# Start-of-layer restructuring: first group's adjacency conversion on the Vector engine, mean row from summed activations, values and unpacking spread over the first group

A Trainium2 kernel in raw Bass, reviewed for correctness before it was run.

## The reference

~~~python
import numpy as np
import jax
import jax.numpy as jnp
def _softmax(x, axis=-1):
    return jax.nn.softmax(x, axis=axis)
def _gelu(x):
    return jax.nn.gelu(x, approximate=True)
def _silu(x):
    return jax.nn.silu(x)
def _sigmoid(x):
    return jax.nn.sigmoid(x)
def _layernorm(x, axis=-1, eps=1e-05):
    m = jnp.mean(x, axis=axis, keepdims=True)
    v = jnp.var(x, axis=axis, keepdims=True)
    return (x - m) / jnp.sqrt(v + eps)
def _scatter_add(tgt, idx, src, axis=0):
    return tgt.at[idx].add(src)
def _segment_sum(src, seg, n):
    return jax.ops.segment_sum(src, seg, n)
kernel_name = 'mk_adj_preln_d4_adj_r2_2b6bec'
def setup_inputs(seed: int=0):
    np.random.seed(seed)
    _w = jnp.asarray
    def _rec_inputs():
        import jax
        import jax.numpy as jnp
        _gk = jax.random.key(seed)
        x = -0.000929 + 1 * jax.random.normal(jax.random.fold_in(_gk, 1), (8192, 128), jnp.float32)
        _w = (1.0 + jnp.arange(8192, dtype=jnp.float32)) ** (-0.5)
        _w = _w / _w.mean()
        _pij = jnp.clip(0.000976562 * _w[:, None] * _w[None, :], 0.0, 1.0)
        _a = jax.random.uniform(jax.random.fold_in(_gk, 2), (8192, 8192)) < _pij
        adj = _a.astype(jnp.int32)
        return (x, adj)
    x, adj = _rec_inputs()
    def _L0_gnn_setup():
        import jax, jax.numpy as jnp
        import numpy as np
        ALPHA = 0.2
        NEG_BIG = -9000000000000000.0
        key = jax.random.key(seed)
        k1, k2, k3, k4 = jax.random.split(key, 4)
        N, F_IN, F_OUT = (4096, 128, 128)
        h = jax.random.normal(k1, (N, F_IN), dtype=jnp.float32)
        adj = jax.random.randint(k2, (N, N), 0, 2, dtype=jnp.int32)
        W = jax.random.normal(k3, (F_IN, F_OUT), dtype=jnp.float32) * (1.0 / np.sqrt(F_IN))
        a = jax.random.normal(k4, (2 * F_OUT, 1), dtype=jnp.float32) * (1.0 / np.sqrt(2 * F_OUT))
        return {'h': h, 'adj': adj, 'W': W, 'a': a}
    _L0_gnn_all = _L0_gnn_setup()
    _L0_gnn_in = {k: v for k, v in _L0_gnn_all.items() if k in ('W', 'a')}
    del _L0_gnn_all
    def _L1_gnn_setup():
        import jax, jax.numpy as jnp
        import numpy as np
        N = 4096
        D_IN = 128
        D_OUT = 128
        ALPHA = 0.2
        NEG = -9000000000000000.0
        key = jax.random.key(seed)
        k1, k2, k3, k4 = jax.random.split(key, 4)
        input = jax.random.normal(k1, (N, D_IN), dtype=jnp.float32)
        adj = jax.random.randint(k2, (N, N), 0, 2, dtype=jnp.int32)
        lim_w = 1.414 * np.sqrt(6.0 / (D_IN + D_OUT))
        W = jax.random.uniform(k3, (D_IN, D_OUT), jnp.float32, -lim_w, lim_w)
        lim_a = 1.414 * np.sqrt(6.0 / (2 * D_OUT + 1))
        a = jax.random.uniform(k4, (2 * D_OUT, 1), jnp.float32, -lim_a, lim_a)
        return {'input': input, 'adj': adj, 'W': W, 'a': a}
    _L1_gnn_all = _L1_gnn_setup()
    _L1_gnn_in = {k: v for k, v in _L1_gnn_all.items() if k in ('W', 'a')}
    del _L1_gnn_all
    def _L2_gnn_setup():
        import jax, jax.numpy as jnp
        import numpy as np
        N = 4096
        IN = 128
        OUT = 128
        THR = 0.0001
        ALPHA = 0.2
        NEG = -1000000000.0
        key = jax.random.key(seed)
        k1, k2, k3, k4 = jax.random.split(key, 4)
        inp = jax.random.normal(k1, (N, IN), jnp.float32)
        W = jax.random.normal(k2, (IN, OUT), jnp.float32) * (1.414 * np.sqrt(2.0 / (IN + OUT)))
        a = jax.random.normal(k3, (2 * OUT, 1), jnp.float32) * (1.414 * np.sqrt(2.0 / (2 * OUT + 1)))
        adj = jax.random.randint(k4, (N, N), 0, 2, jnp.int32)
        return {'input': inp, 'W': W, 'a': a, 'adj': adj, 'M': N}
    _L2_gnn_all = _L2_gnn_setup()
    _L2_gnn_in = {k: v for k, v in _L2_gnn_all.items() if k in ('W', 'a')}
    del _L2_gnn_all
    def _L3_gnn_setup():
        import jax, jax.numpy as jnp
        import numpy as np
        N = 4096
        IN_F = 128
        OUT_F = 128
        ALPHA = 0.2
        NEG_INF = -9000000000000000.0
        key = jax.random.key(seed)
        k1, k2, k3, k4 = jax.random.split(key, 4)
        h = jax.random.normal(k1, (N, IN_F), dtype=jnp.float32)
        adj = jax.random.randint(k2, (N, N), 0, 2, dtype=jnp.int32)
        W = jax.random.normal(k3, (IN_F, OUT_F), dtype=jnp.float32) * (1.0 / np.sqrt(IN_F))
        limit = 1.414 * np.sqrt(6.0 / (2 * OUT_F + 1))
        a = jax.random.uniform(k4, (2 * OUT_F, 1), dtype=jnp.float32, minval=-limit, maxval=limit)
        return {'h': h, 'adj': adj, 'W': W, 'a': a}
    _L3_gnn_all = _L3_gnn_setup()
    _L3_gnn_in = {k: v for k, v in _L3_gnn_all.items() if k in ('W', 'a')}
    del _L3_gnn_all
    return {'x': x, 'adj': adj, 'L0_gnn_W': _L0_gnn_in['W'], 'L0_gnn_a': _L0_gnn_in['a'], 'L1_gnn_W': _L1_gnn_in['W'], 'L1_gnn_a': _L1_gnn_in['a'], 'L2_gnn_W': _L2_gnn_in['W'], 'L2_gnn_a': _L2_gnn_in['a'], 'L3_gnn_W': _L3_gnn_in['W'], 'L3_gnn_a': _L3_gnn_in['a']}
def reference(x, adj, L0_gnn_W, L0_gnn_a, L1_gnn_W, L1_gnn_a, L2_gnn_W, L2_gnn_a, L3_gnn_W, L3_gnn_a):
    import jax
    import jax.numpy as jnp
    def _L0_gnn_ref(h, adj, W, a):
        import jax, jax.numpy as jnp
        import numpy as np
        ALPHA = 0.2
        NEG_BIG = -9000000000000000.0
        Wh = h @ W
        F_out = Wh.shape[1]
        a1 = a[:F_out, 0]
        a2 = a[F_out:, 0]
        e = (Wh @ a1)[:, None] + (Wh @ a2)[None, :]
        e = jnp.where(e >= 0, e, ALPHA * e)
        scores = jnp.where(adj > 0, e, NEG_BIG)
        attention = jax.nn.softmax(scores, axis=1)
        return attention @ Wh
    def _L1_gnn_ref(input, adj, W, a):
        import jax, jax.numpy as jnp
        import numpy as np
        N = 4096
        D_IN = 128
        D_OUT = 128
        ALPHA = 0.2
        NEG = -9000000000000000.0
        h = input @ W
        a1 = a[:D_OUT, 0]
        a2 = a[D_OUT:, 0]
        e = (h @ a1)[:, None] + (h @ a2)[None, :]
        e = jnp.where(e > 0, e, ALPHA * e)
        e = jnp.where(adj > 0, e, NEG)
        attention = jax.nn.softmax(e, axis=1)
        h_prime = attention @ h
        return jax.nn.elu(h_prime)
    def _L2_gnn_ref(input, W, a, adj, M):
        import jax, jax.numpy as jnp
        import numpy as np
        N = 4096
        IN = 128
        OUT = 128
        THR = 0.0001
        ALPHA = 0.2
        NEG = -1000000000.0
        h = input @ W
        a_src = a[:OUT, 0]
        a_dst = a[OUT:, 0]
        e = jax.nn.leaky_relu((h[:M] @ a_src)[:, None] + (h @ a_dst)[None, :], negative_slope=ALPHA)
        valid = (adj[:M] > 0) & (h.sum(axis=1) != 0)[None, :]
        att = jax.nn.softmax(jnp.where(valid, e, NEG), axis=1)
        att = jnp.where(valid, att, 0.0)
        L = valid.sum(axis=1).astype(h.dtype)
        top = att.max(axis=1)
        attention = jnp.where(att >= THR, att, 0.0) * L[:, None]
        attention = jnp.where((top > THR)[:, None], attention, 0.0)
        h_prime = attention @ h
        return jax.nn.elu(h[:M] + h_prime)
    def _L3_gnn_ref(h, adj, W, a):
        import jax, jax.numpy as jnp
        import numpy as np
        N = 4096
        IN_F = 128
        OUT_F = 128
        ALPHA = 0.2
        NEG_INF = -9000000000000000.0
        Wh = h @ W
        a1 = a[:OUT_F, 0]
        a2 = a[OUT_F:, 0]
        s1 = Wh @ a1
        s2 = Wh @ a2
        e = jax.nn.leaky_relu(s1[:, None] + s2[None, :], negative_slope=ALPHA)
        masked = jnp.where(adj > 0, e, NEG_INF)
        attention = jax.nn.softmax(masked, axis=1)
        h_prime = attention @ Wh
        return jax.nn.elu(h_prime)
    h = jnp.maximum(_layernorm(x, axis=-1), 0.0)
    x = x + _L0_gnn_ref(h, adj, L0_gnn_W, L0_gnn_a)
    h = jnp.maximum(_layernorm(x, axis=-1), 0.0)
    x = x + _L1_gnn_ref(h, adj, L1_gnn_W, L1_gnn_a)
    h = jnp.maximum(_layernorm(x, axis=-1), 0.0)
    x = x + _L2_gnn_ref(h, L2_gnn_W, L2_gnn_a, adj, 8192)
    h = jnp.maximum(_layernorm(x, axis=-1), 0.0)
    x = x + _L3_gnn_ref(h, adj, L3_gnn_W, L3_gnn_a)
    return x
_drawn_inputs = setup_inputs
def setup_inputs(seed=0):
    import zlib
    import numpy as np
    out = dict(_drawn_inputs(seed))
    spreads = {}
    factors = {'L3_gnn_a': 6.484}
    for name, (base, spread) in spreads.items():
        noise = np.random.default_rng([zlib.crc32(name.encode()), seed]).standard_normal(out[name].shape)
        drawn = base * np.exp(spread * noise) if base else spread * noise
        out[name] = jnp.asarray(drawn.astype(out[name].dtype))
    for name, factor in factors.items():
        out[name] = (out[name] * factor).astype(out[name].dtype)
    return out
~~~

## The kernel before

This version passed the check below.

Parts that the change does not touch are left out, as marked.

~~~python
from contextlib import ExitStack
import numpy as np
import concourse.bass as bass
from concourse import mybir
P = 128
F = 128
N = 8192
BLOCKS = 4
W = P * BLOCKS
GROUPS = N // W
KT = N // P
CHUNKS = 4
JC = KT // CHUNKS
WORDS = W // 16
RING = 8
AJ = 2
PIECES = KT // AJ
QP = PIECES // CHUNKS
ADJ_RING = 4
BIN_RING = 2
STEEP = 2.0 ** 20
VRING = 2
ONE = 0x4000
MASK_VALUE = 2.0
ALPHA = 0.2
EPS = 1e-5
THR = 1e-4
BIG = 2.0 ** 60
LN_SHIFT = 43
# ... lines 30 to 33 left out
ALU = mybir.AluOpType
ACT = mybir.ActivationFunctionType
AX = mybir.AxisListType
RMAX = bass.bass_isa.ReduceOp.max
SWEEPS = [(0, "full"), (1, "full"), (2, "counted"), (3, "full"), (2, "kept")]
REDO = 4
MAIN = range(4)
REPROJECT = 4
# ... lines 42 to 45 left out
class Group:
    def __init__(self, half, parity):
        self.half, self.parity = half, parity
        self.value = half * 2 + parity
def every_group(eng, body, tail):
    body(Group(0, 0), None, True)
    with eng.Fori(0, GROUPS // 2 - 1) as p:
# ... lines 53 to 55 left out
    tail(Group(GROUPS // 2 - 1, 1))
def every_quad(eng, body):
    body(0, False)
    with eng.Fori(1, CHUNKS - 1) as m:
# ... lines 60 to 76 left out
def build(nc, x, adj, ws, avs, out):
    x_rows = x.rearrange("(g q p) f -> g p q f", q=BLOCKS, p=P)
    out_rows = out.rearrange("(g q p) f -> g p q f", q=BLOCKS, p=P)
    xs = nc.dram_tensor("x_between_layers", (N, F), F32).ap()
    xs_rows = xs.rearrange("(g q p) f -> g p q f", q=BLOCKS, p=P)
    x3 = nc.dram_tensor("x_of_layer_3", (N, F), F32).ap()
    x3_rows = x3.rearrange("(g q p) f -> g p q f", q=BLOCKS, p=P)
    wh2 = nc.dram_tensor("wh_of_layer_2", (N, F), F32).ap()
    wh2_rows = wh2.rearrange("(g q p) f -> g p q f", q=BLOCKS, p=P)
    adj_pieces = adj.rearrange("(g q p) (k c) -> g k p q c", q=BLOCKS, p=P, c=AJ * P)
    with ExitStack() as ctx:
        def sb(name, shape, dt):
            return ctx.enter_context(nc.sbuf_tensor(name, shape, dt))
        def ps(name, shape):
            return ctx.enter_context(nc.psum_tensor(name, shape, F32))
        def sem(name):
            return ctx.enter_context(nc.semaphore(name))
        bits = sb("bits", [P, GROUPS, KT, WORDS], U16)
        vals = sb("vals", [P, KT, F + 1], F32)
        wh = sb("wh", [P, KT, F], F32)
        mask = sb("mask", [P, 2, JC, W], U16)
        q = sb("q", [P, RING, W], F32)
        rrow = sb("rrow", [P, 2, W], F32)
        taurow = sb("taurow", [P, W], F32)
        keep = sb("keep", [P, VRING, 2, W], BF16)
        diag = sb("diag", [P, BLOCKS, P], F32)
        xin = sb("xin", [P, BLOCKS, F], F32)
        xnew = sb("xnew", [P, BLOCKS, F], F32)
        e = sb("e", [P, BLOCKS, F], F32)
        hT = sb("hT", [P, BLOCKS, F], F32)
        w_sb = sb("w_sb", [P, 4, F + 2], F32)
        a_sb = sb("a_sb", [P, 4, 2], F32)
        ident = sb("ident", [P, P], F32)
        ones = sb("ones", [P, P], F32)
        nth = sb("nth", [P, P], F32)
        threshold = sb("threshold", [P, 1], F32)
        packer = sb("packer", [P, BLOCKS, WORDS], BF16)
        mean = sb("mean", [P, F], F32)
        s = sb("s", [P, 2, KT], F32)
        smax = sb("smax", [P, 1], F32)
        S = sb("S", [P, 1], F32)
        shift = sb("shift", [P, 2], F32)
        R = sb("R", [P, KT], F32)
        D = sb("D", [P, KT], F32)
# ... lines 121 to 182 left out
        tr_done = [sem(f"tr_done{k}") for k in range(5)]
        hT_ready = [sem(f"hT_ready{k}") for k in range(5)]
        wh_done = [sem(f"wh_done{k}") for k in range(5)]
        wh_ready = [sem(f"wh_ready{k}") for k in range(5)]
        ln_chain = [sem(f"ln_chain{k}") for k in range(5)]
        out_chain = [sem(f"out_chain{k}") for k in range(5)]
        rec_ready = [sem(f"rec_ready{k}") for k in range(4)]
        elu_neg = [sem(f"elu_neg{k}") for k in range(5)]
        elu_arg = [sem(f"elu_arg{k}") for k in range(5)]
        elu_exp = [sem(f"elu_exp{k}") for k in range(5)]
        x_new = [sem(f"x_new{k}") for k in range(5)]
        x_in = [[sem(f"x_in{k}_{b}") for b in range(2)] for k in range(6)]
        x_out = [[sem(f"x_out{k}_{b}") for b in range(2)] for k in range(4)]
        smax_ready = sem("smax_ready")
        S_ready = sem("S_ready")
        mean_done = sem("mean_done")
        shift_ready = sem("shift_ready")
        exps_ready = sem("exps_ready")
        vals_ready = sem("vals_ready")
        edge_chain = sem("edge_chain")
        log_arg = sem("log_arg")
        log_ready = sem("log_ready")
        redo_stored = sem("redo_stored")
        wh_rows_in = sem("wh_rows_in")
        redo_known = sem("redo_known")
        own = [0, 0, 0, 0, 1]
        groups_before = [k * GROUPS for k in MAIN] + [0]
        rows_of = [1, 1, 1, 1, 2]
        mean_index = {0: 0, 1: 1, 3: 2}
        CONSTS = 6 + 16
        block = ctx.enter_context(nc.Block())
        @block.sync
        def _(sp):
            for k in range(4):
                sp.dma_start(w_sb[:, k, 0:F], ws[k]).then_inc(weights_in, 16)
                for c in range(2):
                    sp.dma_start(a_sb[:, k, c:c + 1], avs[k][c * F:(c + 1) * F, :]).then_inc(weights_in, 16)
            def load_rows(k, src, g, to=xin):
                sp.dma_start(to[:, :, :], src[g.value]).then_inc(x_in[k][g.parity], 16)
            def load_piece(before, slot, g, k):
                if not isinstance(before, int) or before >= ADJ_RING:
                    sp.wait_ge(adj_binary, before + (1 - ADJ_RING))
                sp.dma_start(adj_int[:, slot, :, :], adj_pieces[g, k]).then_inc(adj_in[slot], 16)
            load_rows(5, x_rows, Group(0, 0))
            def first_loads(m, last):
                for n in range(4):
# ... lines 229 to 236 left out
            for k in range(4):
                src = [x_rows, xs_rows, xs_rows, x3_rows][k]
                dst = [xs_rows, xs_rows, x3_rows, out_rows][k]
                if k == 0:
                    sp.wait_ge(h_ready[0], GROUPS)
                load_rows(k, src, Group(0, 0))
                if k == 2:
                    sp.wait_ge(wh_ready[2], GROUPS)
                    sp.dma_start(wh2.rearrange("(t p) f -> p t f", p=P), wh[:, :, :])\
                        .then_inc(redo_stored, 16)
# ... lines 247 to 252 left out
                if k == 0:
# ... lines 254 to 263 left out
                    for b in range(2):
                        sp.wait_ge(x_out[k][b], 16 * (GROUPS // 2))
                    continue
                with sp.Fori(0, GROUPS // 2 - 1) as p:
# ... lines 268 to 273 left out
                for b in range(2):
                    sp.wait_ge(x_out[k][b], 16 * (GROUPS // 2))
                if k == 2:
                    sp.wait_ge(redo_known, 1)
                    groups = sp.value_load(redo_groups[0:1, 0:1], min_val=1, max_val=GROUPS)
                    with sp.Fori(0, groups) as p:
                        g = RedoGroup(p)
                        sp.wait_ge(redo_stored, g.value * 16 + 16)
                        load_rows(REDO, xs_rows, g)
                        sp.wait_ge(row_done[1], g.value * 2 + 2)
                        sp.dma_start(wh_rows[:, :, :], wh2_rows[g.value]).then_inc(wh_rows_in, 16)
                        sp.wait_ge(x_new[REDO], g.value + 1)
                        sp.dma_start(x3_rows[g.value], xnew[:, :, :]).then_inc(redo_stored, 16)
                    sp.wait_ge(redo_stored, groups * 16 + 16)
        @block.gpsimd
        def _(pool):
            nc.gpsimd.memset(ident[:, :], 0.0).then_inc(consts_ready, 1)
            nc.gpsimd.memset(packer[:, :, :], 0.0).then_inc(consts_ready, 1)
            nc.gpsimd.memset(ones[:, :], 1.0).then_inc(consts_ready, 1)
            nc.gpsimd.memset(nth[:, :], 1.0 / N).then_inc(consts_ready, 1)
            nc.gpsimd.memset(threshold[:, :], -STEEP / 2).then_inc(consts_ready, 1)
            pool.wait_ge(consts_ready, 5)
            nc.gpsimd.affine_select(out=ident[:, :], in_=ident[:, :], compare_op=ALU.not_equal, fill=1.0,
                                    base=0, pattern=[[-1, P]], channel_multiplier=1).then_inc(consts_ready, 1)
            step = 6
            for b in range(BLOCKS):
                for m in range(4):
                    nc.gpsimd.affine_select(out=packer[:, b, :], in_=packer[:, b, :], compare_op=ALU.not_equal,
                                            fill=float(2 ** (4 * b + m)), base=-WORDS * m,
                                            pattern=[[-1, WORDS]], channel_multiplier=1).then_inc(consts_ready, 1)
                    step += 1
                    pool.wait_ge(consts_ready, step)
            for k, to in enumerate([S[:, :], S[:, :], S[:, :], found[:, 0:1], found[:, 1:2], S[:, :]]):
                pool.wait_ge(smax_ready, k + 1)
                nc.gpsimd.partition_all_reduce(to, smax[:, :], P, RMAX).then_inc(S_ready, 1)
        @block.vector
        def _(dve):
            edge = Chain(dve, edge_chain)
            LN_STEPS = 9
            def stats_of(k, xt, g):
# ... lines 314 to 325 left out
            def scales_of(k, g):
# ... lines 327 to 334 left out
                assert ln.n == LN_STEPS - 4
                nc.vector.scalar_tensor_tensor(nm[:, :], mean2[:, :], -0.5, rs[:, :], ALU.mult, ALU.mult)\
                    .then_inc(norm_ready[k], 1)
            dve.wait_ge(consts_ready, CONSTS)
            def first_stats(g):
                dve.wait_ge(x_in[5][g.parity], g.half * 16 + 16)
                stats_of(0, [xin, xnew][g.parity][:, :, :], g)
            first_stats(Group(0, 0))
            def first_scales(g, before, more):
                if before:
                    dve.wait_ge(h_ready[0], g.value)
                scales_of(0, g)
                if more:
                    first_stats(after(g))
            every_group(dve, first_scales, lambda g: None)
            def start_of_layer(k):
                dve.wait_ge(wh_ready[k], GROUPS)
                nc.vector.tensor_reduce(smax[:, :], s[:, 1, :], AX.X, ALU.max).then_inc(smax_ready, 1)
                if k == 2:
                    edge(nc.vector.tensor_reduce(t1[:, :], wh[:, :, :], AX.X, ALU.add))
                    edge(nc.vector.tensor_scalar(valid[:, :], t1[:, :], 0.0, None, ALU.not_equal))
                    edge(nc.vector.tensor_copy(validb[:, :], valid[:, :]))
                    nc.vector.tensor_scalar(sbig[:, :], s[:, 1, :], BIG, None, ALU.mult)
                    edge(nc.vector.tensor_copy(s1_of_2[:, :], s[:, 0, :]))
                dve.wait_ge(S_ready, k + 1 if k < 3 else 6)
                first = nc.vector.tensor_scalar(shift[:, 0:1], S[:, :], ALPHA - 1.0, None, ALU.mult)
                if k == 0:
                    first.then_inc(acc_free[0], 1)
                nc.vector.tensor_scalar(shift[:, 1:2], S[:, :], -ALPHA, None, ALU.mult)
                nc.vector.tensor_scalar(t2[:, :], s[:, 0, :], S[:, 0:1], 0.0, ALU.add, ALU.max)\
                    .then_inc(shift_ready, 1)
                dve.wait_ge(exps_ready, k + 1)
                if k == 2:
                    edge(nc.vector.tensor_tensor(D[:, :], D[:, :], valid[:, :], ALU.mult))
                nc.vector.tensor_copy(vals[:, :, F], D[:, :])
                for c in range(CHUNKS):
                    t = slice(c * JC, (c + 1) * JC)
                    nc.vector.tensor_tensor(vals[:, t, 0:F], wh[:, t, :],
                                            D[:, t].rearrange("p (t o) -> p t o", o=1).broadcast_to([P, JC, F]),
                                            ALU.mult).then_inc(vals_ready, 1)
                if k != 2:
                    dve.wait_ge(mean_done, mean_index[k] + 1)
                    edge(nc.vector.tensor_copy(mean[:, :], ps_s[:, 128:128 + F]))
            def thresholds():
                nc.vector.tensor_reduce(least[:, 0:1], sbig[:, :], AX.X, ALU.min)
                for n in range(GROUPS):
                    last = nc.vector.memset(number[:, n * BLOCKS:(n + 1) * BLOCKS], float(n + 1))
                edge(last)
                nc.vector.tensor_scalar(smax[:, :], least[:, 0:1], -1.0 / BIG, None, ALU.mult).then_inc(smax_ready, 1)
                edge(nc.vector.tensor_scalar(t1[:, :], den[:, :], THR / MASK_VALUE * 2.0 ** LN_SHIFT,
                                             2.0 ** -60, ALU.mult, ALU.max))
                nc.vector.tensor_scalar(t2[:, :], s1_of_2[:, :], S[:, 0:1], None, ALU.add).then_inc(log_arg, 1)
                dve.wait_ge(log_ready, 1)
                edge(nc.vector.scalar_tensor_tensor(t2[:, :], t2[:, :], ALPHA, t2[:, :], ALU.mult, ALU.max))
                edge(nc.vector.scalar_tensor_tensor(t1[:, :], t1[:, :], -LN_SHIFT * float(np.log(2.0)), t2[:, :],
                                                    ALU.add, ALU.add))
                edge(nc.vector.scalar_tensor_tensor(t1[:, :], t1[:, :], 1.0 / ALPHA, t1[:, :], ALU.mult, ALU.min))
                edge(nc.vector.tensor_tensor(tau[:, :], t1[:, :], s1_of_2[:, :], ALU.subtract))
                dve.wait_ge(S_ready, 4)
                edge(nc.vector.tensor_scalar(least[:, 1:2], found[:, 0:1], -1.0, None, ALU.mult))
                edge(nc.vector.scalar_tensor_tensor(t1[:, :], tau[:, :], least[:, 1:2], number[:, :],
                                                    ALU.is_ge, ALU.mult))
                nc.vector.tensor_reduce(smax[:, :], t1[:, :], AX.X, ALU.max).then_inc(smax_ready, 1)
                dve.wait_ge(S_ready, 5)
                nc.vector.tensor_scalar(redo_groups[:, :], found[:, 1:2], 1.0, None, ALU.max)\
                    .then_inc(redo_known, 1)
                dve.wait_ge(redo_known, 1)
            def column(t, i):
                return t[:, i:i + 1]
            def chunk(sw, g, c, middle):
                kind = SWEEPS[sw][1]
                done = (g.value + groups_before[sw]) * KT + c * JC
                buf = 0 if sw == 0 else c % 2
                if sw == 0:
                    if not isinstance(done, int) or done > 0:
                        dve.wait_ge(q_ready[0], done)
                    dve.wait_ge(bits_ready, g.value * CHUNKS + (c + 1))
                if kind == "counted":
                    if not isinstance(done, int) or done >= 2 * JC:
                        dve.wait_ge(q_used[own[sw]], done - JC)
                for b in range(16):
                    op, amount = (ALU.logical_shift_left, 14 - b) if b <= 14 else (ALU.logical_shift_right, 1)
                    last = nc.vector.tensor_scalar(
                        mask[:, buf, :, b * WORDS:(b + 1) * WORDS],
                        bits[:, g.value, c * JC:(c + 1) * JC, :], amount, ONE, op, ALU.bitwise_and)
                last.then_inc(mask_ready[own[sw]], 1)
                dve.wait_ge(mask_ready[own[sw]], (g.value + groups_before[sw]) * CHUNKS + (c + 1))
                for j in range(JC):
                    if kind == "kept" and j % 2 == 0:
                        t = g.value * (KT // 2) + (c * JC + j) // 2
                        dve.wait_ge(keep_ready, t + 1)
                        pair = mask_bf[:, buf, j:j + 2, :]
                        nc.vector.tensor_tensor(pair, pair, keep[:, ((c * JC + j) // 2) % VRING, :, :], ALU.min)\
                            .then_inc(mask_kept, 1)
                        dve.wait_ge(mask_kept, t + 1)
                    tile = done + j
                    if (c * JC + j >= RING if sw == REDO else not isinstance(tile, int) or tile >= RING):
                        dve.wait_ge(q_used[own[sw]], tile + (1 - RING))
                    nc.vector.scalar_tensor_tensor(
                        q[:, j % RING, :], rrow[:, g.parity, :], column(R, c * JC + j), mask_bf[:, buf, j, :],
                        ALU.max, ALU.mult).then_inc(q_ready[own[sw]], 1)
                    if j == JC // 2 - 1:
                        middle()
            OUT_STEPS = {"full": 4, "counted": 5, "kept": 1}
            def scales_of_outputs(sw, g):
# ... lines 440 to 444 left out
                chain.at(g.value * OUT_STEPS[kind])
                dve.wait_ge(q_used[own[sw]], (g.value + (groups_before[sw] + 1)) * KT)
                dens = a[:, :, F:2 * (F + 1):F + 1]
                chain(nc.vector.tensor_copy(den4[:, :].rearrange("p (a b) -> p a b", a=2), dens))
# ... lines 449 to 459 left out
            def outputs(sw, g):
                k, kind = SWEEPS[sw]
                chain = Chain(dve, out_chain[sw])
                chain.at((g.value + 1) * OUT_STEPS[kind] - 1)
                dve.wait_ge(acc_free[own[sw]], g.value + (groups_before[sw] + (1 if sw == REDO else 2)))
                if kind == "full":
                    for b in range(BLOCKS):
# ... lines 467 to 478 left out
            def new_rows(sw, g):
# ... lines 480 to 482 left out
                if k == 0:
                    nc.vector.tensor_tensor(xn, xin[:, :, :], o[:, :, :], ALU.add).then_inc(x_new[sw], 1)
                else:
                    chain = Chain(dve, out_chain[sw])
# ... lines 487 to 495 left out
            def rows_scaled(sw, g):
                k, kind = SWEEPS[sw]
                if k < 3:
                    scales_of(next_projection(sw), g)
            def body(sw):
                def group(g, before, more):
                    n = rows_of[sw] * g.value + (groups_before[sw] + rows_of[sw])
                    dve.wait_ge(row_ready[own[sw]], n)
                    for c in range(CHUNKS):
                        def middle():
                            if before and c == 1:
                                outputs(sw, before)
                            if before and c == 2:
                                new_rows(sw, before)
                        chunk(sw, g, c, middle)
                        if before and c == 0:
                            scales_of_outputs(sw, before)
                        if before and c == 2:
                            rows_scaled(sw, before)
                return group
            def last_tail(sw):
                def tail(g):
                    scales_of_outputs(sw, g)
                    outputs(sw, g)
                    new_rows(sw, g)
                    rows_scaled(sw, g)
                return tail
            for sw in MAIN:
                start_of_layer(sw)
                every_group(dve, body(sw), last_tail(sw))
                if sw == 2:
                    thresholds()
                    with dve.Fori(0, dve.value_load(redo_groups[0:1, 0:1], min_val=1, max_val=GROUPS)) as p:
                        g = RedoGroup(p)
                        body(REDO)(g, None, False)
                        last_tail(REDO)(g)
                        dve.wait_ge(wh_ready[REPROJECT], g.value + 1)
        @block.tensor
        def _(pe):
            def transposes(k, g):
                pe.wait_ge(h_ready[k], g.value + 1)
                for b in range(BLOCKS):
                    last = nc.tensor.transpose(ps_tr[:, b * P:(b + 1) * P], h[:, b, :], ident[:, :])
                last.then_inc(tr_done[k], 1)
            def project(k, g):
                pe.wait_ge(hT_ready[k], g.value + 1)
                for b in range(BLOCKS):
                    last = nc.tensor.matmul(projected[:, b // 2, b % 2, :], hT[:, b, :], w_sb[:, layer_of(k), :],
                                            start=True, stop=True)
                last.then_inc(wh_done[k], 1)
            pe.wait_ge(weights_in, 16 * 12)
            pe.wait_ge(consts_ready, CONSTS)
            for k in range(4):
                last = nc.tensor.transpose(ps_tr[:, k * P:(k + 1) * P], w_sb[:, k, 0:F], ident[:, :])
            last.then_inc(wT_done, 1)
            pe.wait_ge(wT_copied, 1)
            for k in range(4):
                last = nc.tensor.matmul(ps_s[:, 2 * k:2 * k + 2], wT[:, k, :], a_sb[:, k, :], start=True, stop=True)
            last.then_inc(wa_done, 1)
            pe.wait_ge(wa_copied, 1)
            def pack(pieces_before, chunks_before, i, slot):
                if i == 0 and (not isinstance(chunks_before, int) or chunks_before > 0):
                    pe.wait_ge(bits_ready, chunks_before)
                pe.wait_ge(adj_binary, pieces_before + 1)
                for t in range(AJ):
                    at = (i * AJ + t) * WORDS
                    for b in range(BLOCKS):
                        last = nc.tensor.matmul(ps_pack[:, at:at + WORDS], adj_bf[:, slot, b, t * P:(t + 1) * P],
                                                packer[:, b, :], start=(b == 0), stop=(b == BLOCKS - 1))
                last.then_inc(adj_packed, 1)
            def first_rows(m, last):
                for n in range(4):
                    g = Group(m * 2 + n // 2, n % 2)
                    transposes(0, g)
                    for j in range(2):
                        pack(m * QP + (2 * n + j), m, 2 * n + j, j)
                    project(0, g)
            every_quad(pe, first_rows)
            def spread(sw, g, n):
                if n < rows_of[sw]:
                    done = rows_of[sw] * g.value + (groups_before[sw] + n)
                    pe.wait_ge(diag_ready[own[sw]], done + 1)
                    if (n == 1 if sw == REDO else not isinstance(done, int) or done > 0):
                        pe.wait_ge(row_ready[own[sw]], done)
                    for b in range(BLOCKS):
                        last = nc.tensor.matmul(ps_bc[:, b * P:(b + 1) * P], ones[:, :], diag[:, b, :],
                                                start=True, stop=True)
                    last.then_inc(row_done[own[sw]], 1)
            def mean_row(k):
                pe.wait_ge(wh_ready[k], GROUPS)
                for t in range(KT):
                    last = nc.tensor.matmul(ps_s[:, 128:128 + F], nth[:, :], wh[:, t, :],
                                            start=(t == 0), stop=(t == KT - 1))
                last.then_inc(mean_done, 1)
            def sweep_chunk(sw, g, c, middle, more):
                kind = SWEEPS[sw][1]
                a = acc[g.parity]
                for j in range(JC):
                    t = c * JC + j
                    pe.wait_ge(q_ready[own[sw]], (g.value + groups_before[sw]) * KT + (t + 1))
                    for b in range(BLOCKS):
                        at = (b % 2) * (F + 1)
                        last = nc.tensor.matmul(a[:, b // 2, at:at + F + 1], q[:, j % RING, b * P:(b + 1) * P],
                                                vals[:, t, :], start=(t == 0 and b % 2 == 0), stop=(t == KT - 1),
                                                skip_group_check=True)
                    if kind == "counted":
                        for b in range(BLOCKS):
                            at = 2 * (F + 1) + b
# ... lines 604 to 610 left out
                    if j == JC // 2 - 1:
                        middle()
            def body(sw):
                k, kind = SWEEPS[sw]
                projects = k < 3
                def group(g, before, more):
                    if sw != REDO and (not isinstance(g.value, int) or g.value + groups_before[sw] > 0):
                        pe.wait_ge(acc_free[own[sw]], g.value + groups_before[sw])
                    for c in range(CHUNKS):
                        def middle():
                            if c == 3 and more:
                                spread(sw, after(g), 1)
                            if c == 3 and before and projects:
                                transposes(k + 1, before)
                        sweep_chunk(sw, g, c, middle, more)
                        if c == 1 and more:
                            spread(sw, after(g), 0)
                        if c == 3 and before and projects:
                            project(k + 1, before)
                return group
            def last_tail(sw):
                def tail(g):
                    if SWEEPS[sw][0] < 3:
                        transposes(next_projection(sw), g)
                        project(next_projection(sw), g)
                return tail
            for sw in MAIN:
                spread(sw, Group(0, 0), 0)
                if sw != 2:
                    mean_row(sw)
                pe.wait_ge(vals_ready, CHUNKS * (sw + 1))
                every_group(pe, body(sw), last_tail(sw))
                if sw == 2:
                    pe.wait_ge(redo_known, 1)
                    with pe.Fori(0, pe.value_load(redo_groups[0:1, 0:1], min_val=1, max_val=GROUPS)) as p:
                        g = RedoGroup(p)
                        spread(REDO, g, 0)
                        spread(REDO, g, 1)
                        body(REDO)(g, None, False)
                        last_tail(REDO)(g)
                        pe.wait_ge(wh_ready[REPROJECT], g.value + 1)
        @block.scalar
        def _(act):
            act.wait_ge(wT_done, 1)
            nc.scalar.activation(wT[:, :, :], ps_tr[:, :].rearrange("p (k f) -> p k f", k=4), ACT.Copy)\
                .then_inc(wT_copied, 1)
            act.wait_ge(wa_done, 1)
            nc.scalar.activation(w_sb[:, :, F:F + 2], ps_s[:, 0:8].rearrange("p (k c) -> p k c", k=4), ACT.Copy)\
                .then_inc(wa_copied, 1)
            def deviations(k, g):
                act.wait_ge(var_ready[k], g.value + 1)
                nc.scalar.activation(sd[:, :], ve[:, :], ACT.Sqrt).then_inc(sd_ready[k], 1)
            def normalised(k, xt, g):
                act.wait_ge(norm_ready[k], g.value + 1)
                for b in range(BLOCKS):
                    last = nc.scalar.activation(h[:, b, :], xt[:, b, :], ACT.Relu, bias=nm[:, b:b + 1],
                                                scale=rs[:, b:b + 1])
                last.then_inc(h_ready[k], 1)
            def copy_hT(k, g):
                act.wait_ge(tr_done[k], g.value + 1)
                nc.scalar.activation(hT[:, :, :], ps_tr[:, :].rearrange("p (b f) -> p b f", b=BLOCKS), ACT.Copy)\
                    .then_inc(hT_ready[k], 1)
            def copy_wh(k, g):
                act.wait_ge(wh_done[k], g.value + 1)
                cols = bass.ds(g.value * BLOCKS, BLOCKS)
                nc.scalar.activation(wh[:, cols, :].rearrange("p (a b) f -> p a b f", a=2),
                                     projected[:, :, :, 0:F], ACT.Copy)
                nc.scalar.activation(s[:, :, cols].rearrange("p c (a b) -> p a b c", a=2),
                                     projected[:, :, :, F:F + 2], ACT.Copy).then_inc(wh_ready[k], 1)
            act.wait_ge(consts_ready, CONSTS)
            def binary(pieces_before, rounds, slot, to):
                act.wait_ge(adj_in[slot], rounds * 16 + 16)
                if not isinstance(pieces_before, int) or pieces_before >= BIN_RING:
                    act.wait_ge(adj_packed, pieces_before + (1 - BIN_RING))
                nc.scalar.activation(adj_bf[:, to, :, :], adj_int[:, slot, :, :], ACT.Sigmoid, scale=STEEP,
                                     bias=threshold[:, 0:1]).then_inc(adj_binary, 1)
            def words(g, c):
                act.wait_ge(adj_packed, (g * CHUNKS + c + 1) * QP)
                nc.scalar.activation(bits[:, g, bass.ds(c * JC, JC), :],
                                     ps_pack[:, :].rearrange("p (t n) -> p t n", t=JC), ACT.Copy)\
                    .then_inc(bits_ready, 1)
            deviations(0, Group(0, 0))
            def first_rows(m, last):
                for n in range(4):
                    g = Group(m * 2 + n // 2, n % 2)
                    normalised(0, [xin, xnew][g.parity][:, :, :], g)
                    for j in range(2):
                        i = 2 * n + j
                        binary(m * QP + i, m * (QP // ADJ_RING) + i // ADJ_RING, i % ADJ_RING, j)
                    copy_hT(0, g)
                    if not (last and n == 3):
                        deviations(0, after(g))
                    if n == 3:
                        words(0, m)
                    copy_wh(0, g)
            every_quad(act, first_rows)
            def diagonal(sw, g, n):
                col = [r, tau][n]
                for b in range(BLOCKS):
                    last = nc.scalar.activation(diag[:, b, :], ident[:, :], ACT.Copy,
                                                scale=col[:, bass.ds(g.value * BLOCKS + b, 1)])
                last.then_inc(diag_ready[own[sw]], 1)
            def copy_rows(sw, g, n):
                if n < rows_of[sw]:
                    row = [rrow[:, g.parity, :], taurow[:, :]][n]
                    act.wait_ge(row_done[own[sw]], rows_of[sw] * g.value + (groups_before[sw] + n + 1))
                    nc.scalar.activation(row, ps_bc[:, :], ACT.Copy).then_inc(row_ready[own[sw]], 1)
            def scaled_sums(sw, g):
                kind = SWEEPS[sw][1]
                act.wait_ge(x_in[sw][g.parity], g.half * 16 + 16)
                if kind == "kept":
                    act.wait_ge(q_used[1], g.value * KT + KT)
                else:
                    act.wait_ge(rec_ready[sw], g.value + 1)
                for b in range(BLOCKS):
                    at = (b % 2) * (F + 1)
# ... lines 727 to 730 left out
            def elu_exp_of(sw, g):
                act.wait_ge(elu_arg[sw], g.value + 1)
                nc.scalar.activation(e[:, :, :], o[:, :, :], ACT.Relu, scale=-1.0).then_inc(elu_neg[sw], 1)
                act.wait_ge(elu_neg[sw], g.value + 1)
                nc.scalar.activation(e[:, :, :], e[:, :, :], ACT.Exp, scale=-1.0).then_inc(elu_exp[sw], 1)
            def keep_tile(g, t):
                n = g.value * (KT // 2) + t
                if t >= VRING:
                    act.wait_ge(mask_kept, n + (1 - VRING))
                for j in range(2):
                    last = nc.scalar.activation(keep[:, t % VRING, j, :], taurow[:, :], ACT.Relu,
# ... lines 742 to 786 left out
            for sw in MAIN:
                act.wait_ge(shift_ready, sw + 1)
                nc.scalar.activation(R[:, :], s[:, 1, :], ACT.Exp, scale=1.0 - ALPHA, bias=shift[:, 0:1])
                nc.scalar.activation(D[:, :], s[:, 1, :], ACT.Exp, scale=ALPHA, bias=shift[:, 1:2])
                nc.scalar.activation(r[:, :], t2[:, :], ACT.Exp, scale=ALPHA - 1.0).then_inc(exps_ready, 1)
                act.wait_ge(exps_ready, sw + 1)
                diagonal(sw, Group(0, 0), 0)
                copy_rows(sw, Group(0, 0), 0)
                if sw == 2:
                    act.wait_ge(redo_stored, 16)
                every_group(act, body(sw), last_tail(sw))
                if sw == 2:
                    act.wait_ge(log_arg, 1)
                    nc.scalar.activation(t1[:, :], t1[:, :], ACT.Ln).then_inc(log_ready, 1)
                    act.wait_ge(redo_known, 1)
                    with act.Fori(0, act.value_load(redo_groups[0:1, 0:1], min_val=1, max_val=GROUPS)) as p:
                        g = RedoGroup(p)
                        for n in range(2):
                            diagonal(REDO, g, n)
                            copy_rows(REDO, g, n)
                        act.wait_ge(row_ready[1], g.value * 2 + 2)
                        for t in range(KT // 2):
                            keep_tile(g, t)
                        last_tail(REDO)(g)
_WS = [f"L{k}_gnn_W" for k in range(4)]
_AS = [f"L{k}_gnn_a" for k in range(4)]
def kernel(**inputs):
# ... lines 814 to 819 left out
    for name in ["x", "adj"] + _WS + _AS:
        a = _np.ascontiguousarray(inputs[name])
        arrays[f"in_{name}_dram"] = a
        aps[name] = nc.dram_tensor(f"in_{name}_dram", a.shape, _mybir.dt.from_np(a.dtype), kind="ExternalInput").ap()
    out = nc.dram_tensor("out_0_dram", (N, F), F32, kind="ExternalOutput").ap()
# ... lines 825 to 828 left out
~~~

## The change

The change shortens the stretch at the start of each layer in which the Tensor engine has nothing to do. The mean of Wh is no longer 64 accumulating matmuls over `wh`. `copy_hT` sums h per feature through `accum_out`, and one matmul of that mean with W gives the row. The Vector engine unpacks the first mask chunk while it waits for the projection, and makes `vals` chunk by chunk inside the first group. It also takes over the first group's adjacency conversion from the Scalar engine.

~~~diff
--- before.py
+++ after.py
@@ -107,9 +107,11 @@
         w_sb = sb("w_sb", [P, 4, F + 2], F32)
         a_sb = sb("a_sb", [P, 4, 2], F32)
         ident = sb("ident", [P, P], F32)
         ones = sb("ones", [P, P], F32)
-        nth = sb("nth", [P, P], F32)
+        h_sum = sb("h_sum", [P, GROUPS], F32)
+        h_total = sb("h_total", [P, 1], F32)
+        h_mean = sb("h_mean", [P, P], F32)
         threshold = sb("threshold", [P, 1], F32)
         packer = sb("packer", [P, BLOCKS, WORDS], BF16)
         mean = sb("mean", [P, F], F32)
         s = sb("s", [P, 2, KT], F32)
@@ -194,8 +196,9 @@
         x_in = [[sem(f"x_in{k}_{b}") for b in range(2)] for k in range(6)]
         x_out = [[sem(f"x_out{k}_{b}") for b in range(2)] for k in range(4)]
         smax_ready = sem("smax_ready")
         S_ready = sem("S_ready")
+        h_mean_ready = sem("h_mean_ready")
         mean_done = sem("mean_done")
         shift_ready = sem("shift_ready")
         exps_ready = sem("exps_ready")
         vals_ready = sem("vals_ready")
@@ -208,9 +211,9 @@
         own = [0, 0, 0, 0, 1]
         groups_before = [k * GROUPS for k in MAIN] + [0]
         rows_of = [1, 1, 1, 1, 2]
         mean_index = {0: 0, 1: 1, 3: 2}
-        CONSTS = 6 + 16
+        CONSTS = 5 + 16
         block = ctx.enter_context(nc.Block())
         @block.sync
         def _(sp):
             for k in range(4):
@@ -289,14 +292,13 @@
         def _(pool):
             nc.gpsimd.memset(ident[:, :], 0.0).then_inc(consts_ready, 1)
             nc.gpsimd.memset(packer[:, :, :], 0.0).then_inc(consts_ready, 1)
             nc.gpsimd.memset(ones[:, :], 1.0).then_inc(consts_ready, 1)
-            nc.gpsimd.memset(nth[:, :], 1.0 / N).then_inc(consts_ready, 1)
             nc.gpsimd.memset(threshold[:, :], -STEEP / 2).then_inc(consts_ready, 1)
-            pool.wait_ge(consts_ready, 5)
+            pool.wait_ge(consts_ready, 4)
             nc.gpsimd.affine_select(out=ident[:, :], in_=ident[:, :], compare_op=ALU.not_equal, fill=1.0,
                                     base=0, pattern=[[-1, P]], channel_multiplier=1).then_inc(consts_ready, 1)
-            step = 6
+            step = 5
             for b in range(BLOCKS):
                 for m in range(4):
                     nc.gpsimd.affine_select(out=packer[:, b, :], in_=packer[:, b, :], compare_op=ALU.not_equal,
                                             fill=float(2 ** (4 * b + m)), base=-WORDS * m,
@@ -345,18 +347,36 @@
                     dve.wait_ge(h_ready[0], g.value)
                 scales_of(0, g)
                 if more:
                     first_stats(after(g))
-            every_group(dve, first_scales, lambda g: None)
+            def binary(m, i):
+                slot, n = i % ADJ_RING, m * QP + i
+                dve.wait_ge(adj_in[slot], (m * (QP // ADJ_RING) + i // ADJ_RING) * 16 + 16)
+                if not isinstance(n, int) or n >= BIN_RING:
+                    dve.wait_ge(adj_packed, n + (1 - BIN_RING))
+                nc.vector.tensor_scalar(adj_bf[:, i % BIN_RING, :, :], adj_int[:, slot, :, :], 0, None, ALU.is_gt)\
+                    .then_inc(adj_binary, 1)
+            def first_rows(m, last):
+                for n in range(4):
+                    g = Group(m * 2 + n // 2, n % 2)
+                    first_scales(g, not isinstance(m, int) or m > 0 or n > 0, not (last and n == 3))
+                    for j in range(2):
+                        binary(m, 2 * n + j)
+            every_quad(dve, first_rows)
             def start_of_layer(k):
+                unpack(k, Group(0, 0), 0)
                 dve.wait_ge(wh_ready[k], GROUPS)
                 nc.vector.tensor_reduce(smax[:, :], s[:, 1, :], AX.X, ALU.max).then_inc(smax_ready, 1)
                 if k == 2:
                     edge(nc.vector.tensor_reduce(t1[:, :], wh[:, :, :], AX.X, ALU.add))
                     edge(nc.vector.tensor_scalar(valid[:, :], t1[:, :], 0.0, None, ALU.not_equal))
                     edge(nc.vector.tensor_copy(validb[:, :], valid[:, :]))
                     nc.vector.tensor_scalar(sbig[:, :], s[:, 1, :], BIG, None, ALU.mult)
                     edge(nc.vector.tensor_copy(s1_of_2[:, :], s[:, 0, :]))
+                if k != 2:
+                    edge(nc.vector.tensor_reduce(h_total[:, :], h_sum[:, :], AX.X, ALU.add))
+                    nc.vector.tensor_scalar(h_mean[:, :], ones[:, :], h_total[:, 0:1], 1.0 / N, ALU.mult, ALU.mult)\
+                        .then_inc(h_mean_ready, 1)
                 dve.wait_ge(S_ready, k + 1 if k < 3 else 6)
                 first = nc.vector.tensor_scalar(shift[:, 0:1], S[:, :], ALPHA - 1.0, None, ALU.mult)
                 if k == 0:
                     first.then_inc(acc_free[0], 1)
@@ -366,16 +386,16 @@
                 dve.wait_ge(exps_ready, k + 1)
                 if k == 2:
                     edge(nc.vector.tensor_tensor(D[:, :], D[:, :], valid[:, :], ALU.mult))
                 nc.vector.tensor_copy(vals[:, :, F], D[:, :])
-                for c in range(CHUNKS):
-                    t = slice(c * JC, (c + 1) * JC)
-                    nc.vector.tensor_tensor(vals[:, t, 0:F], wh[:, t, :],
-                                            D[:, t].rearrange("p (t o) -> p t o", o=1).broadcast_to([P, JC, F]),
-                                            ALU.mult).then_inc(vals_ready, 1)
-                if k != 2:
-                    dve.wait_ge(mean_done, mean_index[k] + 1)
-                    edge(nc.vector.tensor_copy(mean[:, :], ps_s[:, 128:128 + F]))
+            def values(c):
+                t = slice(c * JC, (c + 1) * JC)
+                nc.vector.tensor_tensor(vals[:, t, 0:F], wh[:, t, :],
+                                        D[:, t].rearrange("p (t o) -> p t o", o=1).broadcast_to([P, JC, F]),
+                                        ALU.mult).then_inc(vals_ready, 1)
+            def make_mean(k):
+                dve.wait_ge(mean_done, mean_index[k] + 1)
+                edge(nc.vector.tensor_copy(mean[:, :], ps_s[:, 0:F]))
             def thresholds():
                 nc.vector.tensor_reduce(least[:, 0:1], sbig[:, :], AX.X, ALU.min)
                 for n in range(GROUPS):
                     last = nc.vector.memset(number[:, n * BLOCKS:(n + 1) * BLOCKS], float(n + 1))
@@ -400,9 +420,9 @@
                     .then_inc(redo_known, 1)
                 dve.wait_ge(redo_known, 1)
             def column(t, i):
                 return t[:, i:i + 1]
-            def chunk(sw, g, c, middle):
+            def unpack(sw, g, c):
                 kind = SWEEPS[sw][1]
                 done = (g.value + groups_before[sw]) * KT + c * JC
                 buf = 0 if sw == 0 else c % 2
                 if sw == 0:
@@ -417,8 +437,12 @@
                     last = nc.vector.tensor_scalar(
                         mask[:, buf, :, b * WORDS:(b + 1) * WORDS],
                         bits[:, g.value, c * JC:(c + 1) * JC, :], amount, ONE, op, ALU.bitwise_and)
                 last.then_inc(mask_ready[own[sw]], 1)
+            def chunk(sw, g, c, middle):
+                kind = SWEEPS[sw][1]
+                done = (g.value + groups_before[sw]) * KT + c * JC
+                buf = 0 if sw == 0 else c % 2
                 dve.wait_ge(mask_ready[own[sw]], (g.value + groups_before[sw]) * CHUNKS + (c + 1))
                 for j in range(JC):
                     if kind == "kept" and j % 2 == 0:
                         t = g.value * (KT // 2) + (c * JC + j) // 2
@@ -506,9 +530,16 @@
                             if before and c == 1:
                                 outputs(sw, before)
                             if before and c == 2:
                                 new_rows(sw, before)
+                        first = before is None and sw != REDO
+                        if first:
+                            values(c)
+                        if not (first and c == 0):
+                            unpack(sw, g, c)
                         chunk(sw, g, c, middle)
+                        if first and c == 0 and sw != 2:
+                            make_mean(sw)
                         if before and c == 0:
                             scales_of_outputs(sw, before)
                         if before and c == 2:
                             rows_scaled(sw, before)
@@ -581,13 +612,11 @@
                         last = nc.tensor.matmul(ps_bc[:, b * P:(b + 1) * P], ones[:, :], diag[:, b, :],
                                                 start=True, stop=True)
                     last.then_inc(row_done[own[sw]], 1)
             def mean_row(k):
-                pe.wait_ge(wh_ready[k], GROUPS)
-                for t in range(KT):
-                    last = nc.tensor.matmul(ps_s[:, 128:128 + F], nth[:, :], wh[:, t, :],
-                                            start=(t == 0), stop=(t == KT - 1))
-                last.then_inc(mean_done, 1)
+                pe.wait_ge(h_mean_ready, mean_index[k] + 1)
+                nc.tensor.matmul(ps_s[:, 0:F], h_mean[:, :], w_sb[:, k, 0:F], start=True, stop=True)\
+                    .then_inc(mean_done, 1)
             def sweep_chunk(sw, g, c, middle, more):
                 kind = SWEEPS[sw][1]
                 a = acc[g.parity]
                 for j in range(JC):
@@ -621,8 +650,10 @@
                             if c == 3 and more:
                                 spread(sw, after(g), 1)
                             if c == 3 and before and projects:
                                 transposes(k + 1, before)
+                        if before is None and sw != REDO:
+                            pe.wait_ge(vals_ready, CHUNKS * sw + c + 1)
                         sweep_chunk(sw, g, c, middle, more)
                         if c == 1 and more:
                             spread(sw, after(g), 0)
                         if c == 3 and before and projects:
@@ -634,12 +665,11 @@
                         transposes(next_projection(sw), g)
                         project(next_projection(sw), g)
                 return tail
             for sw in MAIN:
-                spread(sw, Group(0, 0), 0)
                 if sw != 2:
                     mean_row(sw)
-                pe.wait_ge(vals_ready, CHUNKS * (sw + 1))
+                spread(sw, Group(0, 0), 0)
                 every_group(pe, body(sw), last_tail(sw))
                 if sw == 2:
                     pe.wait_ge(redo_known, 1)
                     with pe.Fori(0, pe.value_load(redo_groups[0:1, 0:1], min_val=1, max_val=GROUPS)) as p:
@@ -667,10 +697,10 @@
                                                 scale=rs[:, b:b + 1])
                 last.then_inc(h_ready[k], 1)
             def copy_hT(k, g):
                 act.wait_ge(tr_done[k], g.value + 1)
-                nc.scalar.activation(hT[:, :, :], ps_tr[:, :].rearrange("p (b f) -> p b f", b=BLOCKS), ACT.Copy)\
-                    .then_inc(hT_ready[k], 1)
+                nc.scalar.activation(hT[:, :, :], ps_tr[:, :].rearrange("p (b f) -> p b f", b=BLOCKS), ACT.Copy,
+                                     accum_out=h_sum[:, bass.ds(g.value, 1)]).then_inc(hT_ready[k], 1)
             def copy_wh(k, g):
                 act.wait_ge(wh_done[k], g.value + 1)
                 cols = bass.ds(g.value * BLOCKS, BLOCKS)
                 nc.scalar.activation(wh[:, cols, :].rearrange("p (a b) f -> p a b f", a=2),
@@ -679,10 +709,9 @@
                                      projected[:, :, :, F:F + 2], ACT.Copy).then_inc(wh_ready[k], 1)
             act.wait_ge(consts_ready, CONSTS)
             def binary(pieces_before, rounds, slot, to):
                 act.wait_ge(adj_in[slot], rounds * 16 + 16)
-                if not isinstance(pieces_before, int) or pieces_before >= BIN_RING:
-                    act.wait_ge(adj_packed, pieces_before + (1 - BIN_RING))
+                act.wait_ge(adj_packed, pieces_before + (1 - BIN_RING))
                 nc.scalar.activation(adj_bf[:, to, :, :], adj_int[:, slot, :, :], ACT.Sigmoid, scale=STEEP,
                                      bias=threshold[:, 0:1]).then_inc(adj_binary, 1)
             def words(g, c):
                 act.wait_ge(adj_packed, (g * CHUNKS + c + 1) * QP)
@@ -693,11 +722,8 @@
             def first_rows(m, last):
                 for n in range(4):
                     g = Group(m * 2 + n // 2, n % 2)
                     normalised(0, [xin, xnew][g.parity][:, :, :], g)
-                    for j in range(2):
-                        i = 2 * n + j
-                        binary(m * QP + i, m * (QP // ADJ_RING) + i // ADJ_RING, i % ADJ_RING, j)
                     copy_hT(0, g)
                     if not (last and n == 3):
                         deviations(0, after(g))
                     if n == 3:
~~~

## The check

The check is the build for the chip, then a run in the instruction-level simulator with its race detector on. The run must end, and the outputs must be finite and agree with the reference within bounds. The ways it can end:

A. it passes
B. a data race: two accesses to the same memory (SBUF, PSUM or DRAM) that nothing orders, a PSUM bank conflict among them
C. a semaphore race: a wait that different increments can meet, or an increment or clear that is not ordered with a wait and can change what the wait sees
D. deadlock or hang: instructions wait on each other for ever, whether the build finds the cycle, the simulator stops, or the run times out
E. NaN or inf turns up in an output or on the way
F. wrong values: finite, but they differ from the reference by more than the check allows
G. a read of memory that was never written or still holds another tile's data, or an access out of bounds
H. the build refuses the kernel: no space, an operand or instruction that the hardware rules do not allow, or a check of the builder such as low-precision accumulation
I. the chip stops the program with an error

## The review, before the run

**`adj_binary`, now with two producers.** The Vector engine makes increments 1 to 32 (4 quads × 8 pieces); the Scalar engine makes 33 onward in sweep 0.
- Scalar `binary` alone waits only for `adj_packed >= 31` at piece 32, which would not cover piece 31.
- Before that, `words(0, 3)` waits for `adj_packed >= 32`. The 32nd pack waits for `adj_binary >= 32`, so every Vector increment is ordered before the first Scalar one.
- The same wait orders the change of writer on `adj_bf`. The now unconditional Scalar wait is never negative, since pieces there start at 32.
- `adj_in` rounds are `m*2 + i//4`, and the slots are `i % 4` and `i % 2`, as before.

**Deadlock in the prologue.** The Vector engine does scales(g), stats(g+1), then binaries 2g and 2g+1.
- Binary 2g needs `adj_packed >= 2g-1`, which the Tensor engine reaches in its pass g-1.
- stats(g+1) needs rows whose buffer was freed by normalised(g-1).
- On the Scalar engine `deviations(g+1)` comes before `words` and `copy_wh(g)`, so scales(g+1) does not wait on packs 2g and 2g+1. No cycle found.

**Mean row.**
- `hT` has features on partitions, so `accum_out` per group sums 512 rows of each feature. `h_total/N`, spread over 128 columns as the stationary operand against `w_sb[:, k, 0:F]`, gives mean(h)·W on all partitions, which is the mean of Wh.
- All 16 `h_sum` columns are written before `wh_ready[k] >= GROUPS`. `copy_hT(REPROJECT, g)` replaces exactly the redone groups before layer 3 reads them.
- The next layer's write to `h_sum` follows a later `norm_ready`, so it cannot overtake the reduce.
- `h_mean_ready` and `mean_done` count 1, 2, 3 for layers 0, 1, 3. `make_mean` orders the next `h_mean` write after the matmul's read.
- About 2% of rows should have no neighbour, so this path reaches the output.

**`vals`.** `values(c)` comes before `chunk(c)`. The Tensor engine waits for `CHUNKS * sw + c + 1`, which matches four increments per sweep. The denominator column is written before `values(0)`. `wh` and `D` are not rewritten until `copy_wh(k+1, g0)` and the next exps, both behind later Vector work. A full q ring in chunk c needs only values up to c.

**Mask.**
- Chunk 0 of the first group is unpacked once in `start_of_layer` and skipped by `if not (first and c == 0)`. `mask_ready` still rises 4 per group, and REDO unpacks every chunk.
- In sweeps 1 and 2 the early write follows the previous tail's wait for all of `q_used`, so no reader of buffer 0 remains. Sweep 0 waits for `bits_ready >= 1`.
- Sweep 0 uses buffer 0 only, which suggests `adj_int` lies over buffer 1; nothing new touches that half early.

**Constants.** 4 memsets + 1 + 16 = 21 = `CONSTS`; `step` starts at 5, and the inner waits match.

**Rules.** `is_gt` against 0 on int32 into bf16 gives 0.0/1.0. `accum_out` is fp32. Memory grows by about 68 bytes per partition.

**Least trusted: the PSUM bank of `ps_s`.** `make_mean` now reads it after chunk 0, while the Tensor engine is writing `acc[0]` and perhaps packing. Before, the Tensor engine was idle at that copy.
- The definition is not shown. `acc` (4 banks), `projected` (2), `ps_tr`, `ps_bc`, `ps_pack` and `ps_s` would be 10 banks, and the Trainium skill's PSUM page gives 8, so some share.
- Sharing with `ps_bc` is ruled out, because the old spread followed by `mean_row` would already have clashed.
- Sharing with the `projected`/`ps_tr` pair is the natural fit and is safe. In layers 0 and 1 that pair is idle from `wh_ready[k] >= GROUPS` until the next layer's transposes, which depend on Vector work after `make_mean`.
- Sharing with `ps_pack` or `acc[0]` would now clobber or collide.

The Vector engine's edge chain stays static, since the first group's body is outside the loop.

Chances: A 76, B 8, C 3, D 3, E 1, F 4, G 1, H 4, I 0.

Forecast: A.

## The result

The version passed the check.

## Why

The run passed, so no unordered access, unmet wait or wrong value showed in it. The lines that carry the riskiest places are these.

**`adj_binary` with two producers.**
- The Vector engine makes increments 1 to 32, four quads of eight pieces. The Scalar engine makes the later ones.
- A wait for 29 to 32 must not be met by a Scalar increment. In the last quad `words(0, m)` runs `act.wait_ge(adj_packed, (g * CHUNKS + c + 1) * QP)` with 4 × 8 = 32.
- Pack 32 itself waits for `adj_binary` 32, so all Vector increments come before the first Scalar one.
- `binary` alone would wait only for 32 + (1 − 2) = 31 packs at piece 32. Had that been the only order, pieces 31 and 32 could have been counted in either order. This slip is not run.

**The mean.**
- `accum_out=h_sum[:, bass.ds(g.value, 1)]` sits on the instruction that increments `hT_ready`. The chain `hT_ready`, projection, `wh_done`, `copy_wh`, `wh_ready` then orders all 16 columns before `dve.wait_ge(wh_ready[k], GROUPS)`.
- `h_total` is read as a per-partition scalar by the next Vector instruction. The `edge(...)` around the reduce supplies the wait.
- mean(h)·W equals mean(h·W), so one matmul replaces 64.
- A redone group writes its own column again under `copy_hT(4, g)`, and the Vector engine waits for `wh_ready[REPROJECT]` in each trip.

**`h_mean` and `ps_s`.**
- `make_mean` waits for `mean_done` 1, 2, 3. The next layer's writes to `h_mean` and `ps_s` come after it.
- The result moved from columns 128 on to columns 0 on, over the eight columns that held the W·a products. `pe.wait_ge(wa_copied, 1)` comes long before, so their reader has finished.

**`vals` by chunk.**
- The Tensor engine waits for `CHUNKS * sw + c + 1`, at most 16. The Vector engine gives four increments in each of four main sweeps.
- The rewrite for layers 1 and 2 follows `scales_of_outputs`, which waits for every `q_used` of the last group.

**The early mask.**
- `unpack(k, Group(0, 0), 0)` runs once and `if not (first and c == 0)` skips the second one, so `mask_ready` still rises by four per group.
- `sw != REDO` matters: the redo body is also called with `before` as `None`. Without that test it would skip its first unpack, make extra `vals`, and stop the build at `make_mean(4)`, since `mean_index` has no key 4. This slip is not run.

**The prologue.** On the Vector engine `stats(g+1)` comes before pieces 2g and 2g+1. On the Scalar engine `deviations(g+1)` comes before `words` and `copy_wh(g)`. On the lines printed, no wait there depends on work queued behind it; most of the sync engine's `first_loads` is left out.

**Not settled.** The definitions of `ps_s`, `acc` and `ps_pack` are among the lines left out. The pass shows that the new read of `ps_s` during the first group met no reported conflict, but the shown lines do not say which bank it lies in. The Scalar engine's later calls of `binary` are left out too.

## On a chip

The Trainium skill's PSUM page says that two engines in one bank and quadrant at once raise an error and can corrupt data on the chip, so the unseen placement of `ps_s` is the first thing to confirm there. No chip run and no timing is shown, so whether the start of a layer really became shorter is open.

## The review in hindsight

The forecast was right. The deciding step was following the two producers of `adj_binary` through `words(0, 3)`: "The 32nd pack waits for `adj_binary >= 32`, so every Vector increment is ordered before the first Scalar one." That closed the likeliest semaphore race with numbers, and the counts for `vals_ready`, `mask_ready` and `CONSTS` were worked out as well.

Two flaws are real. "About 2% of rows should have no neighbour" takes the rate of the last rows for all of them. The drawn weights give an expected degree near 4 only at the end and more before it, so the average is nearer half a percent, some 43 rows. The conclusion that the mean reaches the output stands.

The review also passed over the move of the mean from `ps_s[:, 128:128 + F]` to `ps_s[:, 0:F]`, over the columns that held the earlier W·a products. `wa_copied` comes long before, so their reader has finished, but that line should have been quoted. The bank of `ps_s` could not be closed from the lines printed, and the review rightly named it as least trusted.

## What to carry to other kernels

When a second engine takes over part of a semaphore's increments, find the wait that puts the last increment of the producer that goes first before the first increment of the other, and compute both values. When one bulk step is split over the first trip of a loop, check that the "first" test leaves out every other caller with the same arguments, and that the total increments stay the same. When a PSUM read moves into a busy stretch, look up which bank it lies in and which engines read or write that bank at that time.
